# A change to a kernel

A Trainium2 kernel in raw Bass. Each change is traced through the code before it is run; then its result is given, and at the end why.

## The inputs

From the reference program:

~~~python
kernel_name = 'mk_dlrm_tower_d1_rec_r8_3512b1'
~~~

The reference program's inputs, by name, type and shape:

~~~text
r_dense_features: float32 [512, 128]
ids: int32 [512, 26]
tbl_0: float32 [125000, 128]
tbl_1: float32 [1250, 128]
tbl_2: float32 [1000, 128]
tbl_3: float32 [12500, 128]
tbl_4: float32 [12500, 128]
tbl_5: float32 [1250, 128]
tbl_6: float32 [1000, 128]
tbl_7: float32 [1000, 128]
tbl_8: float32 [1000, 128]
tbl_9: float32 [1250, 128]
tbl_10: float32 [1000, 128]
tbl_11: float32 [1000, 128]
tbl_12: float32 [1250, 128]
tbl_13: float32 [1250, 128]
tbl_14: float32 [1000, 128]
tbl_15: float32 [1250, 128]
tbl_16: float32 [12500, 128]
tbl_17: float32 [12500, 128]
tbl_18: float32 [1000, 128]
tbl_19: float32 [1000, 128]
tbl_20: float32 [12500, 128]
tbl_21: float32 [1250, 128]
tbl_22: float32 [1250, 128]
tbl_23: float32 [1000, 128]
tbl_24: float32 [1250, 128]
tbl_25: float32 [1000, 128]
W_top1: float32 [607, 512]
b_top1: float32 [512]
W_top2: float32 [512, 256]
b_top2: float32 [256]
W_top3: float32 [256, 1]
~~~

## The kernel

This version passes the check below.

~~~python
from contextlib import ExitStack
import concourse.bass as bass
from concourse import mybir
F32 = mybir.dt.float32
F32R = mybir.dt.float32r
I32 = mybir.dt.int32
ALU = mybir.AluOpType
ACT = mybir.ActivationFunctionType
P = 128
D = 128
BATCH = 512
BLOCKS = BATCH // P
TABLES = 26
SLOTS = TABLES + 1
PAD = 32
Q = 4
LOW = 3
CHUNKS = (SLOTS - LOW) // Q
assert CHUNKS * Q == SLOTS - LOW and SLOTS + LOW - 1 <= PAD
GCOLS = SLOTS
HID1, HID2 = 512, 256
NC1 = HID1 // P
SELECTED = (2, 6, 7, 8, 10, 11)
GATHERED = tuple(t for t in range(TABLES) if t not in SELECTED)
SEL = len(SELECTED)
EARLY = SEL + 1
SEL_ROWS = 1024
KSEL = SEL_ROWS // P
K_DVE = [KSEL - 1 - i % 2 for i in range(SEL)]
NG = len(GATHERED)
QUARTERS = 4
QS = P // QUARTERS
PER_TILE = QS // Q
TILES = QUARTERS
PER_DMA = P // QS
REST = NG % PER_DMA
def gather_plan():
    whole = NG - REST
    plan = []
    for quarter in range(QUARTERS):
        s = quarter * QS
        gathers = []
        if quarter == 0 and REST % 2:
            gathers.append((NG - 1, 1, s, P))
        if quarter % 2 == 0 and REST >= 2:
            gathers.append((whole, 2, s, 2 * QS))
        gathers += [(t, PER_DMA, s, QS) for t in range(0, whole, PER_DMA)]
        first = (len(gathers) + 1) // 2
        plan += [gathers[:first], gathers[first:]]
    return plan
def merged(gathers):
    out = []
    for m, (t, n, s, ns) in enumerate(gathers):
        if out and out[-1][3:] == (n, s, ns) and out[-1][2] + n * out[-1][1] == t:
            out[-1] = (out[-1][0], out[-1][1] + 1, *out[-1][2:])
        else:
            out.append((m, 1, t, n, s, ns))
    return out
PLAN = gather_plan()
NGRP = len(PLAN)
assert NGRP == 2 * QUARTERS and max(map(len, PLAN)) <= 4
HALF_GRPS = QUARTERS
GATHERS = sum(len(group) for group in PLAN)
FIRST_GATHER = [sum(len(group) for group in PLAN[:i]) for i in range(NGRP)]
def build(nc, numbers_d, sel_ids_d, ident_d, dense_t_d, sel_tbl_d, tables_d,
          w1_pairs_d, w1_dense_d, b1_d, w2_d, b2_d, w3_d, y_d):
    ctx = ExitStack()
    with ctx:
        def sb(name, shape, dt=F32):
            return ctx.enter_context(nc.sbuf_tensor(name, shape, dt))
        def ps(name, shape):
            return ctx.enter_context(nc.psum_tensor(name, shape, F32))
        def sem(name):
            return ctx.enter_context(nc.semaphore(name))
        numbers = sb("numbers", [P, 2 * BLOCKS * GATHERS + KSEL], I32)
        ids = numbers[:, 0:BLOCKS * GATHERS]
        base = numbers[:, BLOCKS * GATHERS:2 * BLOCKS * GATHERS]
        row_number = numbers[:, 2 * BLOCKS * GATHERS:]
        idx = sb("idx", [P, BLOCKS * GATHERS], I32)
        sel_ids = sb("sel_ids", [P, SEL, BATCH], I32)
        row_id = sb("row_id", [P, KSEL])
        ident = sb("ident", [P, P])
        sel_tbl = [sb(f"sel_tbl{i}", [P, KSEL, D]) for i in range(SEL)]
        tbl_hi = [sb(f"tbl_hi{i}", [P, KSEL, D], F32R) for i in range(2)]
        tbl_lo = [sb(f"tbl_lo{i}", [P, KSEL, D], F32R) for i in range(2)]
        onehot = [sb(f"onehot{i}", [P, KSEL, BATCH], F32R) for i in range(2)]
        early = sb("early", [P, EARLY, BATCH])
        rows = sb("rows", [P, GATHERS, D])
        feat_t = sb("feat_t", [P, P, PAD])
        pairs = sb("pairs", [P, CHUNKS, P])
        w1_pairs = sb("w1_pairs", [P, CHUNKS, HID1])
        w1_dense2 = sb("w1_dense2", [P, 2, HID1])
        w1_dense = sb("w1_dense", [P, HID1])
        b1 = sb("b1", [P, NC1])
        w2 = sb("w2", [P, NC1, HID2])
        b2 = sb("b2", [P, HID2])
        w3 = sb("w3", [P, HID2])
        hid1_t = sb("hid1_t", [P, NC1, P])
        hid2 = sb("hid2", [P, HID2])
        hid2_w3 = sb("hid2_w3", [P, HID2])
        distance = sb("distance", [P, BATCH])
        y = sb("y", [P, BLOCKS])
        ps_tr = [ps(f"ps_tr{i}", [P, 4, P]) for i in range(2)]
        ps_gram = [ps(f"ps_gram{i}", [P, 2, 512]) for i in range(2)]
        ps_l1 = [ps(f"ps_l1{i}", [P, 2, 256]) for i in range(2)]
        ps_sel = [ps_gram[i // 2][:, i % 2, :] for i in range(4)]
        ps_l2 = ps_gram[1][:, 0, 0:HID2]
        numbers_in = sem("numbers_in")
        idx_ready = sem("idx_ready")
        row_id_set = sem("row_id_set")
        sel_ids_in = [sem(f"sel_ids_in{i}") for i in range(SEL)]
        sel_tbl_in = [sem(f"sel_tbl_in{i}") for i in range(SEL)]
        ident_in = sem("ident_in")
        dense_in = sem("dense_in")
        w1_dense_in = sem("w1_dense_in")
        w1_in = sem("w1_in")
        w2_in = sem("w2_in")
        b1_in = sem("b1_in")
        w3_in = sem("w3_in")
        rows_in = [sem(f"rows_in{i}") for i in range(NGRP)]
        low_slots = sem("low_slots")
        pairs_zero = sem("pairs_zero")
        below_dve = sem("below_dve")
        below_act = sem("below_act")
        hid2_biased = sem("hid2_biased")
        distance_done = sem("distance_done")
        w1_dense_sum = sem("w1_dense_sum")
        hi_done = sem("hi_done")
        lo_done = sem("lo_done")
        onehot_dve = sem("onehot_dve")
        onehot_act = sem("onehot_act")
        sel_done = sem("sel_done")
        early_psum = sem("early_psum")
        early_feat = sem("early_feat")
        tr_done = sem("tr_done")
        feat_dve = sem("feat_dve")
        feat_act = sem("feat_act")
        gram_done = sem("gram_done")
        pairs_dve = sem("pairs_dve")
        pairs_act = sem("pairs_act")
        l1_done = sem("l1_done")
        hid1_act = sem("hid1_act")
        hid1_dve = sem("hid1_dve")
        l2_done = sem("l2_done")
        y_done = sem("y_done")
        out_done = sem("out_done")
        block = ctx.enter_context(nc.Block())
        def pairs_out(engine, copy, tile, quads, below, below_count):
            src = ps_gram[tile % 2][:, :, 0:PER_TILE // 2 * Q * GCOLS].rearrange(
                "p h (n j g) -> p h n j g", n=PER_TILE // 2, j=Q)
            own = src[:, :, :, :, LOW:SLOTS].rearrange("p h n j (k q) -> p h n j k q", q=Q)
            dst = pairs[:, :, tile * QS:(tile + 1) * QS].rearrange("p k (h n j) -> p h n j k", h=2, j=Q)
            for j in quads:
                last = copy(dst[96:128, :, :, j, CHUNKS - 2:CHUNKS], src[32 * j:32 * j + 32, :, :, j, 0:2])
            last.then_inc(below, 1)
            for q in range(Q):
                if q == Q - 1:
                    engine.wait_ge(below, below_count)
                for j in quads:
                    last = copy(dst[32 * q:32 * q + SLOTS, :, :, j, :],
                                own[32 * j:32 * j + SLOTS, :, :, j, :, q])
            return last
        @block.sync
        def _(sp):
            sp.dma_start(numbers[:], numbers_d).then_inc(numbers_in, 16)
            for i in range(SEL):
                sp.dma_start(sel_tbl[i][:], sel_tbl_d[i]).then_inc(sel_tbl_in[i], 16)
                sp.dma_start(sel_ids[:, i, :], sel_ids_d[i, :].partition_broadcast(P)).then_inc(sel_ids_in[i], 16)
            sp.dma_start(early[:, 0, :], dense_t_d).then_inc(dense_in, 16)
            sp.dma_start(ident[:], ident_d).then_inc(ident_in, 16)
            sp.dma_start(w1_dense2[:], w1_dense_d).then_inc(w1_dense_in, 16)
            sp.dma_start(w1_pairs[:], w1_pairs_d).then_inc(w1_in, 16)
            sp.dma_start(b1[:], b1_d).then_inc(b1_in, 16)
            sp.dma_start(w2[:], w2_d).then_inc(w2_in, 16)
            sp.dma_start(b2[:], b2_d.partition_broadcast(P)).then_inc(w3_in, 16)
            sp.dma_start(w3[:], w3_d.partition_broadcast(P)).then_inc(w3_in, 16)
            sp.wait_ge(y_done, BLOCKS)
            sp.dma_start(y_d, y[:]).then_inc(out_done, 16)
            sp.wait_ge(out_done, 16)
        def feat_out(copy, i):
            for m, count, t0, n, s0, ns in merged(PLAN[i]):
                g = EARLY + t0
                last = copy(feat_t[:, s0:s0 + ns, g:g + n * count].rearrange("d s f -> d f s"),
                            ps_tr[i % 2][:, m:m + count, :].rearrange("d m (f s) -> d (m f) s", f=n))
            return last
        @block.gpsimd
        def _(pool):
            pool.wait_ge(numbers_in, 16)
            nc.gpsimd.tensor_tensor(idx[:], ids, base, ALU.add).then_inc(idx_ready, 1)
            pool.wait_ge(idx_ready, 1)
            for c in range(BLOCKS):
                for i, gathers in enumerate(PLAN):
                    if c >= 1:
                        pool.wait_ge(tr_done, (c - 1) * NGRP + i + 1)
                    for n in range(FIRST_GATHER[i], FIRST_GATHER[i] + len(gathers)):
                        col = c * GATHERS + n
                        pool.indirect_dma_start(
                            out=rows[:, n, :], out_offset=None, in_=tables_d,
                            in_offset=bass.IndirectOffsetOnAxis(ap=idx[:, col:col + 1], axis=0),
                        ).then_inc(rows_in[i], 16)
        @block.tensor
        def _(pe):
            def transposes(c, i):
                quarter = i // 2
                pe.wait_ge(rows_in[i], (c + 1) * (16 * len(PLAN[i])))
                if i % 2 == 0:
                    pe.wait_ge(feat_dve, c * HALF_GRPS + (1 + quarter))
                elif quarter >= 1:
                    pe.wait_ge(feat_act, c * HALF_GRPS + quarter)
                for m in range(len(PLAN[i])):
                    last = nc.tensor.transpose(ps_tr[i % 2][:, m, :], rows[:, FIRST_GATHER[i] + m, :], ident[:])
                last.then_inc(tr_done, 1)
            def quarter_transposes(c, quarter):
                transposes(c, 2 * quarter)
                transposes(c, 2 * quarter + 1)
            def gram(c, tile):
                pe.wait_ge(feat_dve, c * HALF_GRPS + (tile + 2))
                pe.wait_ge(feat_act, c * HALF_GRPS + (tile + 1))
                if tile == 0:
                    pe.wait_ge(early_feat, c + 1)
                    pe.wait_ge(low_slots, c + 1)
                if tile >= 2:
                    pe.wait_ge(pairs_dve, c * TILES + (tile - 1))
                    pe.wait_ge(pairs_act, c * TILES + (tile - 1))
                for n in range(PER_TILE):
                    s = tile * QS + n * Q
                    half, m = divmod(n, PER_TILE // 2)
                    last = nc.tensor.matmul(
                        ps_gram[tile % 2][:, half, m * Q * GCOLS:(m + 1) * Q * GCOLS],
                        feat_t[:, s:s + Q, :].rearrange("d s f -> d (s f)"),
                        feat_t[:, s:s + Q, 0:GCOLS], start=True, stop=True)
                last.then_inc(gram_done, 1)
            def hidden1_dense(c):
                for h in range(NC1):
                    nc.tensor.matmul(ps_l1[h // 2][:, h % 2, 0:P], w1_dense[:, h * P:(h + 1) * P],
                                     early[:, 0, bass.ts(c, P)], start=(h % 2 == 0), stop=False,
                                     skip_group_check=True)
            def hidden1_pairs(c):
                pe.wait_ge(pairs_dve, (c + 1) * TILES)
                pe.wait_ge(pairs_act, (c + 1) * TILES)
                for h in range(NC1):
                    for k in range(CHUNKS):
                        last = nc.tensor.matmul(ps_l1[h // 2][:, h % 2, 0:P], w1_pairs[:, k, h * P:(h + 1) * P],
                                                pairs[:, k, :], start=False, stop=(k == CHUNKS - 1),
                                                skip_group_check=True)
                    if h % 2 == 1:
                        last.then_inc(l1_done, 1)
            def hidden2(c):
                for h in range(NC1):
                    if h == 0:
                        pe.wait_ge(hid1_act, c + 1)
                    if h == 2:
                        pe.wait_ge(hid1_dve, c + 1)
                    last = nc.tensor.matmul(ps_l2, hid1_t[:, h, :], w2[:, h, :], start=(h == 0), stop=(h == NC1 - 1))
                last.then_inc(l2_done, 1)
            for i in range(SEL):
                if i == SEL - 2:
                    pe.wait_ge(ident_in, 16)
                    quarter_transposes(0, 0)
                pe.wait_ge(hi_done, i + 1)
                if i >= 4:
                    pe.wait_ge(sel_done, i - 3)
                for k in range(KSEL):
                    if k < K_DVE[i]:
                        pe.wait_ge(onehot_dve, sum(K_DVE[:i]) + k + 1)
                    else:
                        pe.wait_ge(onehot_act, i * KSEL + k - sum(K_DVE[:i + 1]) + 1)
                    nc.tensor.matmul(ps_sel[i % 4], tbl_hi[i % 2][:, k, :], onehot[i % 2][:, k, :],
                                     start=(k == 0), stop=False)
                pe.wait_ge(lo_done, i + 1)
                for k in range(KSEL):
                    last = nc.tensor.matmul(ps_sel[i % 4], tbl_lo[i % 2][:, k, :], onehot[i % 2][:, k, :],
                                            start=False, stop=(k == KSEL - 1))
                last.then_inc(early_psum, 1)
            quarter_transposes(0, 1)
            gram(0, 0)
            pe.wait_ge(dense_in, 16)
            pe.wait_ge(w1_dense_sum, 1)
            pe.wait_ge(w1_in, 16)
            pe.wait_ge(w2_in, 16)
            with pe.Fori(0, BLOCKS - 1) as c:
                quarter_transposes(c, 2)
                gram(c, 1)
                quarter_transposes(c, 3)
                gram(c, 2)
                gram(c, 3)
                hidden1_dense(c)
                quarter_transposes(c + 1, 0)
                hidden1_pairs(c)
                quarter_transposes(c + 1, 1)
                hidden2(c)
                gram(c + 1, 0)
            c = BLOCKS - 1
            quarter_transposes(c, 2)
            gram(c, 1)
            gram(c, 2)
            transposes(c, 6)
            hidden1_dense(c)
            transposes(c, 7)
            gram(c, 3)
            hidden1_pairs(c)
            hidden2(c)
        @block.scalar
        def _(act):
            def repeated_slots(c):
                nc.scalar.copy(feat_t[:, :, SLOTS:SLOTS + LOW - 1].rearrange("d s f -> d f s"),
                               early[:, 1:LOW, bass.ts(c, P)]).then_inc(low_slots, 1)
            def early_slots(c):
                nc.scalar.copy(feat_t[:, :, 0:EARLY].rearrange("d s f -> d f s"),
                               early[:, :, bass.ts(c, P)]).then_inc(early_feat, 1)
            def gathered_slots(c, quarter):
                for i in (2 * quarter, 2 * quarter + 1):
                    if i % 2 == 1:
                        act.wait_ge(tr_done, c * NGRP + (i + 1))
                        feat_out(nc.scalar.copy, i).then_inc(feat_act, 1)
            def interactions(c, tile):
                act.wait_ge(gram_done, c * TILES + (tile + 1))
                pairs_out(act, nc.scalar.copy, tile, (0, 1), below_act, c * TILES + (tile + 1)).then_inc(pairs_act, 1)
            def second_half(c):
                gathered_slots(c, 2)
                interactions(c, 1)
                gathered_slots(c, 3)
                interactions(c, 2)
                interactions(c, 3)
            def hidden1(c):
                act.wait_ge(l1_done, c * 2 + 1)
                for h in range(2):
                    last = nc.scalar.activation(hid1_t[:, h, :], ps_l1[0][:, h, 0:P], ACT.Relu, bias=b1[:, h:h + 1])
                last.then_inc(hid1_act, 1)
            for i in range(SEL):
                act.wait_ge(sel_tbl_in[i], 16)
                if i >= 2:
                    act.wait_ge(early_psum, i - 1)
                nc.scalar.copy(tbl_hi[i % 2][:], sel_tbl[i][:]).then_inc(hi_done, 1)
                act.wait_ge(row_id_set, 1)
                act.wait_ge(sel_ids_in[i], 16)
                for k in range(K_DVE[i], KSEL):
                    n = i * KSEL + k - sum(K_DVE[:i + 1])
                    if n >= 1:
                        act.wait_ge(onehot_act, n)
                    nc.scalar.activation(distance[:], sel_ids[:, i, :], ACT.Abs, bias=row_id[:, k:k + 1],
                                         scale=-1.0).then_inc(distance_done, 1)
                    act.wait_ge(distance_done, n + 1)
                    nc.scalar.activation(onehot[i % 2][:, k, :], distance[:], ACT.Relu, bias=1.0,
                                         scale=-1.0).then_inc(onehot_act, 1)
                if i >= 1:
                    act.wait_ge(early_psum, i)
                    nc.scalar.copy(early[:, i, :], ps_sel[(i - 1) % 4]).then_inc(sel_done, 1)
            act.wait_ge(feat_dve, 1)
            act.wait_ge(sel_done, LOW - 1)
            repeated_slots(0)
            gathered_slots(0, 0)
            act.wait_ge(early_psum, SEL)
            nc.scalar.copy(early[:, SEL, :], ps_sel[(SEL - 1) % 4]).then_inc(sel_done, 1)
            act.wait_ge(sel_done, SEL)
            act.wait_ge(dense_in, 16)
            act.wait_ge(b1_in, 16)
            act.wait_ge(pairs_zero, 1)
            early_slots(0)
            gathered_slots(0, 1)
            interactions(0, 0)
            with act.Fori(0, BLOCKS - 1) as c:
                second_half(c)
                repeated_slots(c + 1)
                early_slots(c + 1)
                gathered_slots(c + 1, 0)
                hidden1(c)
                gathered_slots(c + 1, 1)
                interactions(c + 1, 0)
            second_half(BLOCKS - 1)
            hidden1(BLOCKS - 1)
        @block.vector
        def _(dve):
            nc.vector.memset(feat_t[:, :, SLOTS + LOW - 1:PAD], 0.0).then_inc(feat_dve, 1)
            nc.vector.memset(pairs[:], 0.0).then_inc(pairs_zero, 1)
            dve.wait_ge(numbers_in, 16)
            nc.vector.tensor_copy(row_id[:], row_number).then_inc(row_id_set, 1)
            dve.wait_ge(row_id_set, 1)
            for i in range(SEL):
                dve.wait_ge(sel_ids_in[i], 16)
                if i >= 2:
                    dve.wait_ge(early_psum, i - 1)
                for k in range(K_DVE[i]):
                    nc.vector.tensor_scalar(onehot[i % 2][:, k, :], sel_ids[:, i, :], row_id[:, k:k + 1],
                                            None, ALU.is_equal).then_inc(onehot_dve, 1)
                dve.wait_ge(hi_done, i + 1)
                nc.vector.tensor_tensor(tbl_lo[i % 2][:], sel_tbl[i][:], tbl_hi[i % 2][:].bitcast(F32),
                                        ALU.subtract).then_inc(lo_done, 1)
            def gathered_slots(c, quarter):
                for i in (2 * quarter, 2 * quarter + 1):
                    if i % 2 == 0:
                        dve.wait_ge(tr_done, c * NGRP + (i + 1))
                        feat_out(nc.vector.tensor_copy, i).then_inc(feat_dve, 1)
            def interactions(c, tile):
                dve.wait_ge(gram_done, c * TILES + (tile + 1))
                pairs_out(dve, nc.vector.tensor_copy, tile, (2, 3), below_dve, c * TILES + (tile + 1)).then_inc(pairs_dve, 1)
            def second_half(c):
                gathered_slots(c, 2)
                interactions(c, 1)
                gathered_slots(c, 3)
                interactions(c, 2)
                interactions(c, 3)
            def hidden1(c):
                dve.wait_ge(l1_done, c * 2 + 2)
                for h in range(2, 4):
                    last = nc.vector.tensor_scalar(hid1_t[:, h, :], ps_l1[1][:, h % 2, 0:P], b1[:, h:h + 1], 0.0,
                                                   ALU.add, ALU.max)
                last.then_inc(hid1_dve, 1)
            def output(c):
                dve.wait_ge(l2_done, c + 1)
                nc.vector.tensor_tensor(hid2[:], ps_l2, b2[:], ALU.add).then_inc(hid2_biased, 1)
                dve.wait_ge(hid2_biased, c + 1)
                nc.vector.scalar_tensor_tensor(out=hid2_w3[:], in0=hid2[:], scalar=0.0, in1=w3[:], op0=ALU.max,
                                               op1=ALU.mult, accum_out=y[:, bass.ts(c, 1)]).then_inc(y_done, 1)
            gathered_slots(0, 0)
            gathered_slots(0, 1)
            dve.wait_ge(w1_dense_in, 16)
            nc.vector.tensor_tensor(w1_dense[:], w1_dense2[:, 0, :], w1_dense2[:, 1, :],
                                    ALU.add).then_inc(w1_dense_sum, 1)
            dve.wait_ge(b1_in, 16)
            dve.wait_ge(w3_in, 32)
            dve.wait_ge(pairs_zero, 1)
            interactions(0, 0)
            with dve.Fori(0, BLOCKS - 1) as c:
                second_half(c)
                gathered_slots(c + 1, 0)
                hidden1(c)
                output(c)
                gathered_slots(c + 1, 1)
                interactions(c + 1, 0)
            second_half(BLOCKS - 1)
            hidden1(BLOCKS - 1)
            output(BLOCKS - 1)
def kernel(**inputs):
    import numpy as np
    import concourse.bacc as bacc
    from concourse.bass_utils import run_bass_kernel_spmd
    nc = bacc.Bacc("TRN2", target_bir_lowering=False, num_devices=1)
    arrays = {}
    def give(name, a):
        name = "in_" + name
        arrays[name] = np.ascontiguousarray(a)
        return nc.dram_tensor(name, arrays[name].shape, mybir.dt.from_np(arrays[name].dtype),
                              kind="ExternalInput").ap()
    ids = np.asarray(inputs["ids"])
    dense = np.asarray(inputs["r_dense_features"])
    w1 = np.asarray(inputs["W_top1"])
    slot_feature = [0] + [1 + t for t in SELECTED] + [1 + t for t in GATHERED]
    tri_i, tri_j = np.triu_indices(SLOTS, k=1)
    pair_row = {(int(i), int(j)): D + n for n, (i, j) in enumerate(zip(tri_i, tri_j))}
    w1_pairs = np.zeros((P, CHUNKS, HID1), w1.dtype)
    places = {(f, g): (PAD * ((g - LOW) % Q) + f, (g - LOW) // Q) for g in range(LOW, SLOTS) for f in range(g)}
    for f in range(LOW - 1):
        for g in range(f + 1, LOW):
            places[f, g] = (PAD * (Q - 1) + SLOTS + g - 1, CHUNKS - 2 + f)
    for (f, g), (row, chunk) in places.items():
        i, j = sorted((slot_feature[f], slot_feature[g]))
        w1_pairs[row, chunk] = w1[pair_row[i, j]]
    sel_tbl = np.zeros((SEL, SEL_ROWS, D), np.float32)
    for n, t in enumerate(SELECTED):
        sel_tbl[n, :inputs[f"tbl_{t}"].shape[0]] = np.asarray(inputs[f"tbl_{t}"])
    tbl_rows = [inputs[f"tbl_{t}"].shape[0] for t in GATHERED]
    first_row = np.concatenate([[0], np.cumsum(tbl_rows)[:-1]]).astype(np.int32)
    ids_cols, base_cols = [], []
    for c in range(BLOCKS):
        for gathers in PLAN:
            for t0, n, s0, ns in gathers:
                samples = slice(c * P + s0, c * P + s0 + ns)
                ids_cols.append(np.concatenate([ids[samples, GATHERED[t]] for t in range(t0, t0 + n)]))
                base_cols.append(np.repeat(first_row[t0:t0 + n], ns))
    row_number = np.arange(SEL_ROWS, dtype=np.int32).reshape(P, KSEL)
    args = [
        give("numbers", np.concatenate([np.stack(ids_cols, axis=1), np.stack(base_cols, axis=1), row_number], axis=1)),
        give("sel_ids", ids[:, list(SELECTED)].T),
        give("ident", np.eye(P, dtype=np.float32)),
        give("dense_t", dense.T),
        give("sel_tbl", sel_tbl.reshape(SEL, P, KSEL, D)),
        give("tables", np.concatenate([np.asarray(inputs[f"tbl_{t}"]) for t in GATHERED])),
        give("w1_pairs", w1_pairs),
        give("w1_dense", np.stack([w1[:D], w1[-D:]], axis=1)),
        give("b1", np.asarray(inputs["b_top1"]).reshape(NC1, P).T),
        give("w2", np.asarray(inputs["W_top2"]).reshape(NC1, P, HID2).transpose(1, 0, 2)),
        give("b2", np.asarray(inputs["b_top2"])),
        give("w3", np.asarray(inputs["W_top3"]).reshape(HID2)),
    ]
    y = nc.dram_tensor("out_y", (P, BLOCKS), F32, kind="ExternalOutput").ap()
    build(nc, *args, y)
    result = run_bass_kernel_spmd(nc, [arrays], core_ids=[0])
    return np.asarray(result.results[0]["out_y"]).T.reshape(BATCH, 1)
~~~

## The check

Each version is built for the chip and then run in the instruction-level simulator with its race detector on. The run must end, and the outputs must be finite and agree with the reference within bounds. A version can fail by a data race, a semaphore race, a deadlock, NaN or inf, wrong values, a read of memory that it has not written, or a refusal by the build. The simulator fills memory that was never written with NaN and refuses most reads of bytes that still belong to an earlier tile. The race detector takes semaphore waits and drains, with what follows from them, as order. Queue order serves between TensorE's matmuls and transposes, except in the row-tile case below; on another engine it does not order a compute instruction's write after an earlier compute instruction's read, whatever the distance. It also counts as data races, when nothing orders them, two engines on one PSUM bank and 32-partition quadrant, reads included; two matmuls from different row tiles of one tiling mode into one bank and quadrant; and two Pool instructions in which different Q7 cores both read or both write the same 16 partitions, the cores being counted from each operand's start partition. A wait on an engine's compute instruction covers its earlier compute instructions. Most reads of SBUF or PSUM bytes last written under another tensor's name are refused, padding included.

## Change 1, to the kernel above

~~~diff
--- before.py
+++ after.py
@@ -132,6 +132,7 @@
         sel_done = sem("sel_done")
         early_psum = sem("early_psum")
         early_feat = sem("early_feat")
+        last_early_feat = sem("last_early_feat")
         tr_done = sem("tr_done")
         feat_dve = sem("feat_dve")
         feat_act = sem("feat_act")
@@ -219,6 +220,7 @@
                 if tile == 0:
                     pe.wait_ge(early_feat, c + 1)
                     pe.wait_ge(low_slots, c + 1)
+                    pe.wait_ge(last_early_feat, c + 1)
                 if tile >= 2:
                     pe.wait_ge(pairs_dve, c * TILES + (tile - 1))
                     pe.wait_ge(pairs_act, c * TILES + (tile - 1))
@@ -294,9 +296,8 @@
             quarter_transposes(c, 2)
             gram(c, 1)
             gram(c, 2)
-            transposes(c, 6)
+            quarter_transposes(c, 3)
             hidden1_dense(c)
-            transposes(c, 7)
             gram(c, 3)
             hidden1_pairs(c)
             hidden2(c)
@@ -306,8 +307,10 @@
                 nc.scalar.copy(feat_t[:, :, SLOTS:SLOTS + LOW - 1].rearrange("d s f -> d f s"),
                                early[:, 1:LOW, bass.ts(c, P)]).then_inc(low_slots, 1)
             def early_slots(c):
-                nc.scalar.copy(feat_t[:, :, 0:EARLY].rearrange("d s f -> d f s"),
-                               early[:, :, bass.ts(c, P)]).then_inc(early_feat, 1)
+                nc.scalar.copy(feat_t[:, :, 0:SEL].rearrange("d s f -> d f s"),
+                               early[:, 0:SEL, bass.ts(c, P)]).then_inc(early_feat, 1)
+            def last_selected_slot(source):
+                nc.scalar.copy(feat_t[:, :, SEL], source).then_inc(last_early_feat, 1)
             def gathered_slots(c, quarter):
                 for i in (2 * quarter, 2 * quarter + 1):
                     if i % 2 == 1:
@@ -350,19 +353,22 @@
             act.wait_ge(sel_done, LOW - 1)
             repeated_slots(0)
             gathered_slots(0, 0)
+            act.wait_ge(sel_done, SEL - 1)
+            act.wait_ge(dense_in, 16)
+            early_slots(0)
             act.wait_ge(early_psum, SEL)
+            last_selected_slot(ps_sel[(SEL - 1) % 4][:, 0:P])
             nc.scalar.copy(early[:, SEL, :], ps_sel[(SEL - 1) % 4]).then_inc(sel_done, 1)
             act.wait_ge(sel_done, SEL)
-            act.wait_ge(dense_in, 16)
             act.wait_ge(b1_in, 16)
             act.wait_ge(pairs_zero, 1)
-            early_slots(0)
             gathered_slots(0, 1)
             interactions(0, 0)
             with act.Fori(0, BLOCKS - 1) as c:
                 second_half(c)
                 repeated_slots(c + 1)
                 early_slots(c + 1)
+                last_selected_slot(early[:, SEL, bass.ts(c + 1, P)])
                 gathered_slots(c + 1, 0)
                 hidden1(c)
                 gathered_slots(c + 1, 1)
~~~

### Trace

1. The diff, hunk by hunk.
 - Hunk 1 adds the semaphore `last_early_feat`.
 - Hunk 2 adds `pe.wait_ge(last_early_feat, c + 1)` to `gram` for tile 0.
 - Hunk 3 changes the PE epilogue: `quarter_transposes(c, 3)` replaces `transposes(c, 6)` before `hidden1_dense(c)` and `transposes(c, 7)` after it. It touches `ps_tr`, `ps_l1`, `tr_done`.
 - Hunk 4 narrows `early_slots` to slots 0..5 of `feat_t` and `early`, and adds `last_selected_slot(source)`, which writes slot 6 of `feat_t`.
 - Hunk 5 changes the ACT prologue and loop: `early_slots(0)` moves ahead of `early_psum >= SEL`; slot 6 for block 0 is read directly from `ps_sel[1]`; the copy into `early[:, 6, :]` follows it; in the loop slot 6 comes from `early`.

2. Constants: SEL = 6, EARLY = 7, SLOTS = 27, LOW = 3, PER_TILE = 8, TILES = 4, HALF_GRPS = 4. `(SEL - 1) % 4` is 1, and `ps_sel[1]` is `ps_gram[0][:, 1, :]`: the second 2 KiB bank of `ps_gram[0]`, on all four quadrants.

3. Counts of `last_early_feat`. The prologue gives 1, and loop trips c = 0, 1, 2 bring it to 2, 3, 4. PE waits in `gram(0, 0)` for 1, and in `gram(c + 1, 0)` for 2, 3, 4. Only ACT increments it and every wait has its increment, so the count closes.

4. Operands of `last_selected_slot`. The destination `feat_t[:, :, SEL]` is [128, 128] with a step of 32 elements. The source is `ps_sel[1][:, 0:P]`, fp32 [128, 128], or `early[:, 6, bass.ts(c + 1, P)]` of the same shape. ScalarE reads PSUM and writes SBUF, so the operands are legal.

5. Does the earlier `early_slots(0)` read written bytes? It reads `early[:, 0:6, 0:128]`. Row 0 comes from the dense DMA, covered by `act.wait_ge(dense_in, 16)`. Rows 1..5 come from the copies at i = 1..5 in the selection loop, five increments of `sel_done`; `act.wait_ge(sel_done, SEL - 1)` asks for 5. Its writes to slots 0..5 are disjoint from slots 27..28, the memset of 29..31 and the gathered slots from 7 up. That closes.

6. Does the loop read of `early[:, 6, ...]` follow its write? The copy increments `sel_done` to 6 and `act.wait_ge(sel_done, SEL)` precedes the loop. The write of `feat_t` slot 6 for block c + 1 follows `interactions(c, 3)`, which waits for `gram_done` at c * 4 + 4, so the last gram of block c has finished reading. Both sides close.

7. The epilogue, c = 3. `transposes(3, 6)` waits for `feat_dve` 3 * 4 + 4 = 16 and `transposes(3, 7)` for `feat_act` 15. DVE and ACT reach these in `gathered_slots(3, 2)`, which needs only `quarter_transposes(3, 2)`, already issued. Neither consumer waits on `hidden1_dense`. No cycle arises, and `ps_l1` is free because `hidden2(2)` waited on `hid1_act` and `hid1_dve`. This hunk is harmless.

8. Who uses `ps_gram[0]` around the end of selection? At i = 5, PE accumulates into `ps_sel[1]` and `last.then_inc(early_psum, 1)` brings that semaphore to 6. ACT passes `act.wait_ge(early_psum, SEL)` and issues two reads of this bank, in this order:
 - `last_selected_slot(ps_sel[(SEL - 1) % 4][:, 0:P])`, incrementing `last_early_feat` to 1;
 - `nc.scalar.copy(early[:, SEL, :], ps_sel[(SEL - 1) % 4]).then_inc(sel_done, 1)`, reading all 512 columns.
 
 Two reads of one PSUM bank on one engine do not collide with each other.

9. Next PE writer of that bank: `gram(0, 0)`, with `ps_gram[tile % 2]` = `ps_gram[0]`. For n = 0..3 half is 0; for n = 4..7 `divmod(n, 4)` gives half 1, m = 0..3, so columns 0..431 of `ps_gram[0][:, 1, :]` are overwritten with `start=True`. The question is whether any wait puts these four matmuls after the 512-column copy.

10. The waits of PE between the last selection matmul and `gram(0, 0)`, with what each covers on ACT:
 - `quarter_transposes(0, 1)` waits for `rows_in[2]` and `rows_in[3]` (DMA), `feat_dve` 2 (DVE's copy of group 0) and `feat_act` 1 (ACT's copy in `gathered_slots(0, 0)`, which stands before both PSUM reads).
 - `gram(0, 0)` waits for `feat_dve` 2 and `feat_act` 1, as above; `early_feat` 1, now incremented by `early_slots(0)` before both PSUM reads; `low_slots` 1, earlier still; and `last_early_feat` 1, incremented by the first of the two reads.
 
 A wait on a compute instruction covers the earlier compute instructions of that engine. The latest ACT instruction covered is `last_selected_slot`, one before the copy.

11. Could order come indirectly? PE waits on `sel_done` only in the selection loop, at most for i - 3 = 2. The next value of `feat_act`, 2, comes after the copy, but PE first asks for it in `transposes(0, 5)`, after `gram(0, 0)`. DVE's path to `feat_dve` 2 goes through `hi_done` and `tr_done`, none after the copy. Before the change `early_slots(0)` stood after `act.wait_ge(sel_done, SEL)`, so `early_feat` 1 carried the copy; moving it dropped that edge, and the new wait stops one instruction short.

12. Consequence. PE may overwrite half 1 while ACT still reads it. The PSUM page of the Trainium skill says that a TensorE write and a ScalarE read on one bank and quadrant at once raise `PSUM_COLLISION`, with wrong data for the reader. The check also counts it as an unordered write after read. It does not depend on the gathers being early: no schedule supplies an edge, though late `rows_in` could hide damaged values.

13. Later damage would be stale or overwritten `early[:, 6, :]` columns for blocks 1..3, giving wrong values, but the race is met first. No deadlock, unwritten read or build refusal was found. The forecast is a data race between ACT's copy of `ps_sel[1]` and the half-1 matmuls of `gram(0, 0)`.

Verdict before the run: it fails with a data race (chance of passing: 4 in 100).

### Result

The version failed with a data race.

~~~text
PsumBankConflict: PSUM bank conflict (core 0): PE WRITE(ps_gram0) and the earlier Activation READ(ps_gram0) both use PSUM bank 3, partitions 0-31, and nothing orders them: the earlier instruction is Activation instruction #34 and engine PE is only synchronized with Activation instructions through #33.
Prior Instruction I-874 : ACT TensorCopy out=[dt.float32@early_set+3072:[[3584, 128], [1, 512]]] in=[dt.float32@ps_gram0_set+512:[[1024, 128], [1, 512]]]  update:S[sel_done]++1
Current Instruction I-532 :  PE Matmult out=[dt.float32@ps_gram0_set+512:[[1024, 128], [1, 108]]] in=[dt.float32@feat_t_set+512:[[4096, 128], [32, 4], [1, 27]], dt.float32@feat_t_set+512:[[4096, 128], [1, 128]]] start_tensor_calc=True stop_tensor_calc=True tile_size=(128, 128) tile_position=(0, 0) 
~~~

## Trying a fix

Steps 9 to 11 found this: Activation #34 is I-874, the `sel_done` copy; PE is synchronized through #33, `last_selected_slot`. I-532 is n = 4, bank 3. Waiting for `sel_done` 6 before half 1 orders it, leaving half 0 and the direct PSUM read early.

~~~diff
--- before.py
+++ after.py
@@ -228,4 +228,6 @@
                     s = tile * QS + n * Q
                     half, m = divmod(n, PER_TILE // 2)
+                    if tile == 0 and n == PER_TILE // 2:
+                        pe.wait_ge(sel_done, SEL)
                     last = nc.tensor.matmul(
                         ps_gram[tile % 2][:, half, m * Q * GCOLS:(m + 1) * Q * GCOLS],
~~~

The sixth `sel_done` increment belongs to the copy itself, so all four half-1 matmuls of `gram(0, 0)` follow its read; half 0 uses another bank, last read before `early_feat`. ACT needs only `early_psum` 6 from PE, given earlier, so no cycle arises. In the loop the count stays 6 and the wait passes at once. A second fault hidden behind the first is the remaining, small risk. Chance of passing: 93 in 100.

The patched version passed the check.

The run confirms that the `sel_done` wait orders the half-1 matmuls after the copy; it was not run on a chip. The patch cures the fault, giving up half 1's overlap with the copy. "ACT needs only `early_psum` 6" is false: `gathered_slots(0, 0)` first needs `tr_done` 2, also given earlier. Putting the copy before `last_selected_slot` would also mend it, with slot 6 later. The epilogue hunk was not tested alone.

## Why change 1 failed

The deciding rule is the check's: a wait on a compute instruction covers that instruction and the earlier compute instructions of that engine, and nothing behind it. In the passing kernel `early_slots(0)` stood after `act.wait_ge(sel_done, SEL)`, so `early_feat` 1 covered the copy.

A chip could be harmed too: the PSUM page of the Trainium skill has a TensorE write and a ScalarE read on one bank and quadrant at the same time raise `PSUM_COLLISION` and mostly spoil the read. Whether they overlap in a given run depends on timing; not run.

The trace in hindsight. The forecast of a data race was right. Step 10 decided it by listing the ACT signals that PE waits for between the last selection matmul and `gram(0, 0)` and stopping at `last_selected_slot`; step 11 excluded an indirect edge. The message bears out both. The damage to blocks 1..3 in step 13 was not run. The patched version leaves the epilogue reorder of step 7 as it was and passes, which agrees with that step.

To carry over. When a signalling instruction is moved earlier on its engine, or a second read of a PSUM bank is added behind one that signals, check that the next writer of that bank, or another engine's next reader of it, is still ordered after the last read, directly or through another engine.
